# A change to a kernel

A Trainium2 kernel in raw Bass. Each change is traced through the code before it is run; then its result is given, and at the end why.

## The inputs

The reference program's inputs, by name, type and shape:

~~~text
L0_attn_x: float32 [4, 512, 128]
L0_attn_qkv_w: float32 [384, 128]
L0_attn_proj_w: float32 [128, 128]
L0_attn_proj_b: float32 [128]
L0_attn_slopes: float32 [16]
L0_ffn_w1_w: float32 [512, 128]
L0_ffn_w1_s: float32 [512]
L0_ffn_w2_w: float32 [512, 128]
L0_ffn_w2_s: float32 [512]
L0_ffn_h1_w: float32 [512, 512]
L0_ffn_h1_s: float32 [512]
L0_ffn_h2_w: float32 [512, 512]
L0_ffn_h2_s: float32 [512]
L0_ffn_w3_w: float32 [128, 512]
L0_ffn_w3_s: float32 [128]
L1_attn_ln_w: float32 [128]
L1_attn_ln_b: float32 [128]
L1_attn_proj_W: float32 [128, 128]
L1_attn_proj_b: float32 [128]
L1_attn_fconv_W: float32 [128, 128]
L1_attn_fconv_b: float32 [128]
L1_attn_bconv_W: float32 [128, 128]
L1_attn_bconv_b: float32 [128]
L1_attn_deltaBC_W: float32 [96, 128]
L1_attn_dt_W: float32 [128, 64]
L1_attn_dt_b: float32 [128]
L1_attn_A_log: float32 [128, 16]
L1_attn_D: float32 [128]
L1_ffn_w_router: float32 [8, 128]
L1_ffn_w_gate: float32 [256, 128]
L1_ffn_w_down: float32 [8, 128, 256]
L2_attn_Mq: float32 [128, 512]
L2_attn_Mk: float32 [128, 512]
L2_attn_Mv: float32 [128, 128]
L2_ffn_r1_w: float32 [64, 134]
L2_ffn_r1_b: float32 [64]
L2_ffn_r2_w: float32 [32, 64]
L2_ffn_w_up: float32 [32, 512, 128]
L2_ffn_w_down: float32 [32, 128, 256]
L2_ffn_a_up: float32 [16, 256, 128]
L2_ffn_a_down: float32 [16, 128, 128]
L3_attn_w_q: float32 [128, 128]
L3_attn_w_k: float32 [128, 128]
L3_attn_w_v: float32 [128, 128]
L3_attn_w_o: float32 [128, 128]
L3_ffn_gate_weight: float32 [8, 128]
L3_ffn_W1: float32 [8, 128, 512]
L3_ffn_b1: float32 [8, 512]
L3_ffn_W2: float32 [8, 512, 128]
L3_ffn_b2: float32 [8, 128]
L3_ffn_Ws1: float32 [128, 512]
L3_ffn_bs1: float32 [512]
L3_ffn_Ws2: float32 [512, 128]
L3_ffn_bs2: float32 [128]
~~~

## The kernel

This version passes the check below. Parts that the changes do not touch are left out, as marked.

~~~python
import concourse.bass as bass
from concourse import mybir
from contextlib import ExitStack
import numpy as np
F32 = mybir.dt.float32
BF16 = mybir.dt.bfloat16
I32 = mybir.dt.int32
U32 = mybir.dt.uint32
ALU = mybir.AluOpType
ACT = mybir.ActivationFunctionType
AX = mybir.AxisListType
B = 4
N = 512
T = B * N
C = 128
P = 128
TT = T // P
LN_EPS = 1e-5
START = 1
# ... lines 20 to 29 left out
    def sb(self, ctx, name, shape, dt=F32):
        return ctx.enter_context(self.nc.sbuf_tensor(name, shape, dt))
    def ps(self, ctx, name, shape, dt=F32):
# ... lines 33 to 57 left out
def layernorm_stage(core, xT, tag, out=None):
# ... lines 59 to 63 left out
    with ExitStack() as mem:
# ... lines 65 to 96 left out
        def _(dve):
            for i in range(B):
                dve.wait_ge(mean_ready, START + done + i + 1)
                nc.vector.tensor_tensor(centred[:, cols(i)], xT[:, cols(i)], mean[:, cols(i)],
                                        ALU.subtract).then_inc(centred_ready, 1)
# ... lines 102 to 104 left out
HEADS = 16
HD = C // HEADS
QT = N // P
KT = N // P
# ... lines 109 to 112 left out
GROUP = 4
GROUPS = HEADS // GROUP
LEAST_AT = 96
# ... lines 116 to 119 left out
def attention_stage(core, A, xT, tag, alibi):
    nc = core.nc
    stacks_dram = nc.dram_tensor(f"{tag}_stacks", (2, B, STACK, HEADS, N), BF16).ap()
    rows = LEAST_AT + LEAST_ROWS + (BIAS_ROWS if alibi else 0)
    with ExitStack() as mem:
        M = {"v": core.sb(mem, f"{tag}_v", [P, TT, C]),
             "wproj": core.sb(mem, f"{tag}_wproj", [C, C]),
             "bproj": core.sb(mem, f"{tag}_bproj", [C, 1]),
             "qs": core.sb(mem, f"{tag}_qs", [rows, HEADS, N], BF16),
             "ks": core.sb(mem, f"{tag}_ks", [rows, HEADS, N], BF16)}
# ... lines 130 to 135 left out
def project_and_split(core, A, xT, tag, stacks_dram, M):
    nc = core.nc
    qs, ks, v_all, wproj, bproj = M["qs"], M["ks"], M["v"], M["wproj"], M["bproj"]
# ... lines 139 to 157 left out
    with ExitStack() as mem:
# ... lines 159 to 161 left out
        qk = core.sb(mem, f"{tag}_qk", [C, 2, 2, N])
# ... lines 163 to 175 left out
        v_ps = core.ps(mem, f"{tag}_v_ps", [P, KT, C])
        block = mem.enter_context(core.block())
        @block.sync
        def _(sp):
# ... lines 180 to 187 left out
            for i in range(B):
                for done, last_part in ((high, 0), (middle, 1), (low, 2)):
                    sp.wait_ge(done, START + i + 1)
                    for s in range(len(Q_PARTS)):
                        for a, part in enumerate((Q_PARTS[s], K_PARTS[s])):
                            if part == last_part:
                                sp.dma_start(stacks_dram[a, i, s * HD:(s + 1) * HD].rearrange("d h t -> h d t"),
                                             parts[:, i % 2, a, part, :]).then_inc(stored[i % 2], 16)
            if alibi:
                for a, dst in enumerate((qs, ks)):
                    sp.wait_ge(rows_ready, START + 2 * B)
                    sp.dma_start(dst[LEAST_AT + LEAST_ROWS:, :, :], rows[:, a, :, :]).then_inc(rows_placed, 16)
# ... lines 200 to 203 left out
        def _(pe):
            pe.wait_ge(w_loaded, START + 16 * 4)
            for i in range(B):
# ... lines 207 to 213 left out
                for t in range(KT):
                    at = (i * KT + t) * P
# ... lines 216 to 219 left out
        def _(act):
            def copy_middle(i):
                act.wait_ge(rest, START + i + 1)
                nc.scalar.activation(parts[:, i % 2, :, 1, :], left[:, i % 2, :, :], ACT.Copy).then_inc(middle, 1)
            if alibi:
                act.wait_ge(slopes_loaded, START + 16 * 5)
            for i in range(B):
# ... lines 227 to 229 left out
                nc.scalar.activation(parts[:, i % 2, :, 0, :], qk[:, i % 2, :, :], ACT.Copy).then_inc(high, 1)
                act.wait_ge(v_ready, START + i + 1)
                nc.scalar.activation(v_all[:, i * KT:(i + 1) * KT, :], v_ps[:, :, :], ACT.Copy).then_inc(v_kept, 1)
                if i > 0:
                    copy_middle(i - 1)
                if alibi:
                    for h in range(i * PART_HEADS, (i + 1) * PART_HEADS):
                        nc.scalar.activation(bias[:, h, :], window[:, :], ACT.Copy, scale=slopes[:, h:h + 1])
            copy_middle(B - 1)
        @block.vector
        def _(dve):
# ... lines 241 to 245 left out
            nc.vector.memset(qs[0:LEAST_AT, :, :], 0.0)
            if alibi:
                dve.wait_ge(slopes_loaded, START + 16 * 5)
                then(nc.vector.tensor_scalar(slope_rest[:, :], slopes[:, :], 8.0, None, ALU.mult))
                for n in range(3):
                    then(nc.vector.tensor_copy(slope_part[:, n, :], slope_rest[:, :]))
                    then(nc.vector.tensor_copy(slope_parts[:, n, :], slope_part[:, n, :]))
                    then(nc.vector.tensor_tensor(slope_rest[:, :], slope_rest[:, :], slope_parts[:, n, :],
                                                 ALU.subtract))
# ... lines 255 to 262 left out
            for i in range(B):
# ... lines 264 to 272 left out
                nc.vector.tensor_tensor(qk[:, i % 2, :, :], prod[:, :, 0, :], prod[:, :, 1, :],
                                        ALU.add).then_inc(rotated, 1)
                if alibi:
                    mine = slice(i * PART_HEADS, (i + 1) * PART_HEADS)
# ... lines 277 to 281 left out
        def _(pool):
            def subtract_middle(i):
                pool.wait_ge(middle, START + i + 1)
                nc.gpsimd.tensor_tensor(parts[:, i % 2, :, 2, :], left[:, i % 2, :, :], parts[:, i % 2, :, 1, :],
                                        ALU.subtract).then_inc(low, 1)
            nc.gpsimd.memset(ks[0:LEAST_AT, :, :], 0.0)
            for i in range(B):
# ... lines 289 to 291 left out
                nc.gpsimd.tensor_tensor(left[:, i % 2, :, :], qk[:, i % 2, :, :], parts[:, i % 2, :, 0, :],
                                        ALU.subtract).then_inc(rest, 1)
                if i > 0:
                    subtract_middle(i - 1)
                if alibi:
                    pool.wait_ge(slope_step, START + SLOPES_SPLIT)
                    for n in range(3):
                        for h in range(i * PART_HEADS, (i + 1) * PART_HEADS):
                            nc.gpsimd.tensor_scalar(M["slopes_diag"][:, n, h, :], core.ident[:, :],
                                                    slope_parts[:, n, h:h + 1], None, ALU.mult)
            subtract_middle(B - 1)
def attend(core, A, xT, tag, stacks_dram, M):
    nc = core.nc
    qs, ks, v_all, wproj, bproj = M["qs"], M["ks"], M["v"], M["wproj"], M["bproj"]
    bias = M.get("bias")
    ROWS = qs.shape[0]
    U = GROUP * QT
    VPAD = 32
    stacks = [core.sem(f"{tag}_stack{g}_loaded") for g in range(GROUPS)]
    scores_ready = core.sem(f"{tag}_scores")
    least_ready = core.sem(f"{tag}_least")
    least_turned = core.sem(f"{tag}_least_turned")
    turn_read = core.sem(f"{tag}_turn_read")
    split_step = core.sem(f"{tag}_split_step")
    least_split = core.sem(f"{tag}_least_split")
# ... lines 317 to 323 left out
    values_ready = core.sem(f"{tag}_values")
# ... lines 325 to 330 left out
    with ExitStack() as mem:
        vpad = core.sb(mem, f"{tag}_vpad", [P, KT, HEADS, VPAD])
        minus = core.sb(mem, f"{tag}_minus", [LEAST_ROWS, HEADS, N], BF16)
        least = core.sb(mem, f"{tag}_least_sb", [P, 2, U])
        least_parts = core.sb(mem, f"{tag}_least_parts", [U, 2, LEAST_ROWS, P], BF16)
        least_rest = core.sb(mem, f"{tag}_least_rest", [U, P])
        probs = core.sb(mem, f"{tag}_probs_sb", [P, 4, 2, N])
        values = core.sb(mem, f"{tag}_values_sb", [P, GROUPS, N])
# ... lines 339 to 342 left out
        spacer = core.sb(mem, f"{tag}_spacer", [1, U])
        s_ps = [core.ps(mem, f"{tag}_s_ps{n}", [P, N]) for n in range(2)]
        t_ps = [core.ps(mem, f"{tag}_t_ps{n}", [P, 2, N]) for n in range(2)]
        o_ps = core.ps(mem, f"{tag}_o_ps", [P, N])
        tail_ps = core.ps(mem, f"{tag}_tail_ps", [P, N])
        block = mem.enter_context(core.block())
        def wait(engine, semaphore, value):
            if not isinstance(value, int) or value > 0:
                engine.wait_ge(semaphore, START + value)
        def has_scores(i):
            return not (isinstance(i, int) and i == B)
        def has_turned(i, g, lag=2):
            if isinstance(i, int):
                return 0 <= GROUPS * i + g - lag < GROUPS * B
            return True
        def before(i, g, lag):
            return (i, g - lag) if g >= lag else (i - 1, g - lag + GROUPS)
# ... lines 360 to 365 left out
        def _(sp):
            def load(g, batch):
                mine = slice(g * GROUP, (g + 1) * GROUP)
                for a, dst in enumerate((qs, ks)):
                    sp.dma_start(dst[0:STACK, mine, :], stacks_dram[a, batch, :, mine, :]).then_inc(stacks[g], 16)
            def steps(i, first=False, last=False):
                for g in range(GROUPS):
                    k = GROUPS * i + g
                    sp.wait_ge(least_split, START + k + 1)
                    for r in range(LEAST_ROWS):
                        sp.dma_start(qs[LEAST_AT + r:LEAST_AT + r + 1, g * GROUP:(g + 1) * GROUP, :]
                                     .rearrange("r h (t p) -> r (h t) p", p=P),
                                     least_parts[:, g % 2, r, :]).then_inc(least_placed[g % 2], 16)
                    if not (first if g < 2 else last):
                        sp.wait_ge(turned_ready, START + U * (k - 1))
                        load((g + 2) % GROUPS, i if g < 2 else i + 1)
            for g in range(GROUPS):
                load(g, 0)
            sp.wait_ge(minus_ready, START + 1)
            sp.dma_start(ks[LEAST_AT:LEAST_AT + LEAST_ROWS, :, :], minus[:, :, :]).then_inc(minus_placed, 16)
            steps(0, first=True)
            with sp.Fori(1, B - 1) as i:
                steps(i)
            steps(B - 1, last=True)
        @block.gpsimd
        def _(pool):
            nc.gpsimd.memset(minus[:, :, :], -1.0).then_inc(minus_ready, 1)
            nc.gpsimd.memset(vpad[:, :, :, :], 0.0).then_inc(v_cleared, 1)
            pool.wait_ge(v_cleared, START + 1)
# ... lines 395 to 401 stand in the diff
        @block.tensor
        def _(pe):
            def scores(i, g, n):
                k = GROUPS * i + g
                h, t = g * GROUP + n // QT, n % QT
                if n == 0:
                    pe.wait_ge(stacks[g], START + (i + 1) * 16 * LOADS)
# ... lines 409 to 415 stand in the diff
                pe.wait_ge(least_ready, START + U * (GROUPS * i + g + 1))
                nc.tensor.transpose(s_ps[g % 2][0:U, 0:P], least[:, g % 2, :], core.ident[:, :]) \
                    .then_inc(least_turned, 1)
            def turned(i, g, n):
                k = GROUPS * i + g
                h, t = g * GROUP + n % GROUP, n // GROUP
                if n == 0:
                    pe.wait_ge(least_placed[g % 2], START + 16 * LEAST_ROWS * (2 * i + g // 2 + 1))
                    if isinstance(i, int) and i == 0 and g == 0:
                        pe.wait_ge(minus_placed, START + 16)
                if n % 2 == 0:
                    wait(pe, probs_ready, U // 2 * k + n // 2 - 1)
                out = t_ps[n // 2 % 2]
                last = nc.tensor.matmul(out[:, n % 2, :], ks[0:ROWS, h, t * P:(t + 1) * P], qs[0:ROWS, h, :],
                                        start=True, stop=bias is None)
                if bias is not None:
                    for r in range(3):
# ... lines 433 to 448 stand in the diff
                if use < QT:
                    if use == 0:
                        pe.wait_ge(values_kept, START + GROUPS * (i + 1))
                    for g in range(GROUPS):
                        last = nc.tensor.transpose(tail_ps[:, g * P:(g + 1) * P], values[:, g, use * P:(use + 1) * P],
                                                   core.ident[:, :])
                elif use == QT:
                    for t in range(QT):
                        last = nc.tensor.transpose(tail_ps[:, t * P:(t + 1) * P], heads[:, t, :], core.ident[:, :])
                else:
                    last = nc.tensor.matmul(tail_ps[:, :], wproj[:, :], headsT[:, :], start=True, stop=True)
                last.then_inc(tail_written, 1)
            def steps(i):
                for g in range(GROUPS):
                    for n in range(U):
                        if has_scores(i):
# ... lines 465 to 486 stand in the diff
            def keep_values(i, g):
# ... lines 488 to 501 stand in the diff
                            nc.scalar.activation(headsT[:, :], tail_ps[:, :], ACT.Copy).then_inc(tail_read, 1)
            run(act, steps)
        @block.vector
        def _(dve):
            def least_of(i, g, n):
                k = GROUPS * i + g
                h, t = g * GROUP + n // QT, n % QT
                dve.wait_ge(scores_ready, START + U * k + n + 1)
                src = s_ps[(g + n) % 2][:, :]
                if bias is not None:
                    nc.vector.memset(spacer[:, n:n + 1], 0.0)
                    at = (QT - 1 - t) * P
                    nc.vector.tensor_tensor_reduce(
                        out=biased[:, n % 2, :], in0=src, in1=bias[:, h, at:at + N], scale=1.0, scalar=3.0e38,
                        op0=ALU.add, op1=ALU.min, accum_out=least[:, g % 2, n:n + 1]).then_inc(least_ready, 1)
# ... lines 517 to 534 stand in the diff
                nc.vector.reciprocal(inverse[:, t % 2, :], src[:, :, HD]).then_inc(inverse_ready, 1)
                dve.wait_ge(inverse_ready, START + QT * i + t + 1)
                nc.vector.tensor_tensor(heads[:, t, :].rearrange("p (h d) -> p h d", d=HD), src[:, :, 0:HD],
                                        spread(inverse[:, t % 2, :], HD), ALU.mult).then_inc(tail_read, 1)
            def add(i):
                dve.wait_ge(tail_written, START + TAIL * (i + 1))
                nc.vector.scalar_tensor_tensor(out=xT[:, cols(i)], in0=tail_ps[:, :], scalar=bproj[:, 0:1],
                                               in1=xT[:, cols(i)], op0=ALU.add, op1=ALU.add).then_inc(tail_read, 1)
            def steps(i):
                for g in range(GROUPS):
# ... lines 545 to 555 stand in the diff
                                add(i - 1)
            run(dve, steps)
HID = 512
HT = HID // P
def gated_mlp_stage(core, A, xT):
    nc = core.nc
    w_loaded = core.sem("f0_w_loaded")
    hidden_loaded = core.sem("f0_hidden_loaded")
    up_ready = core.sem("f0_up")
    silu_ready = core.sem("f0_silu")
    gated_ready = core.sem("f0_gated")
    hid1_ready = core.sem("f0_hid1")
    gelu1_ready = core.sem("f0_gelu1")
# ... lines 569 to 572 left out
    with ExitStack() as mem:
# ... lines 574 to 593 left out
        def _(pe):
# ... lines 595 to 601 left out
            def hidden(layer, src, ready):
                for m in range(HT):
                    for k in range(HT):
                        last = nc.tensor.matmul(hid_ps[m][:, :], wh[:, layer, k, m * P:(m + 1) * P], src[:, k, :],
# ... lines 606 to 694 left out
def ssm_prepare(core, A, xn, delta, du, ud, z, bc_parts, decay, select):
# ... lines 696 to 716 left out
    with ExitStack() as mem:
# ... lines 718 to 730 left out
        ps = [core.ps(mem, f"s_ps{n}", [P, T]) for n in range(2)]
# ... lines 732 to 739 left out
        def _(pe):
# ... lines 741 to 757 left out
            for r in range(BRANCHES):
                pe.wait_ge(left_ready, START + r + 1)
                rows = slice(r * DT_RANK, (r + 1) * DT_RANK)
                product(ps[r], wdt[rows, :], rank[rows, :], v_ps_ready)
        @block.scalar
        def _(act):
# ... lines 764 to 768 left out
            def softplus_terms(n):
                for r in range(BRANCHES):
                    src = ps[1 - r] if n == 0 else ps[r]
# ... lines 772 to 775 left out
                    nc.scalar.activation(v[:, r, :], src[:, :], ACT.Identity, bias=bias).then_inc(v_kept, 1)
                    nc.scalar.activation(e[:, r, :], src[:, :], ACT.Abs, bias=bias).then_inc(abs_ready, 1)
# ... lines 778 to 783 left out
            nc.scalar.activation(rank[:, :], ps[1][:, :], ACT.Copy).then_inc(rank_ready, 1)
            softplus_terms(1)
        @block.vector
        def _(dve):
# ... lines 788 to 795 left out
            for r in range(BRANCHES):
# ... lines 797 to 801 left out
                nc.vector.tensor_tensor(left[:, :], ps[r][0:3 * BC, :], bc_parts[:, r, :],
                                        ALU.subtract).then_inc(left_ready, 1)
# ... lines 804 to 809 left out
        def _(pool):
# ... lines 811 to 814 left out
            for r in range(BRANCHES):
# ... lines 816 to 819 left out
                nc.gpsimd.tensor_tensor(bc_parts[2 * BC:3 * BC, r, :], left[2 * BC:3 * BC, :],
                                        middle[2 * BC:3 * BC, :], ALU.subtract).then_inc(middle_ready, 1)
                pool.wait_ge(middle_ready, START + 3 * r + 3)
def ssm_scan(core, xT, delta, du, ud, z, bc_parts, decay, select):
    nc = core.nc
    RING, C_RING, B_RING = 4, 4, 3
# ... lines 826 to 837 left out
    with ExitStack() as mem:
# ... lines 839 to 850 left out
        def _(pe):
            with pe.Fori(0, B) as i:
                for s in range(STEPS + RING):
                    if s < STEPS:
                        r, n = divmod(s, STATES)
# ... lines 856 to 862 left out
                    if d >= 0:
# ... lines 864 to 866 left out
                        nc.tensor.matmul(y_ps[:, :], core.ident[:, :], hc[:, d % RING, :], start=(d == 0),
                                         stop=(d == STEPS - 1)).then_inc(summed, 1)
        @block.scalar
        def _(act):
            with act.Fori(0, B) as i:
                for s in range(STEPS):
                    r, n = divmod(s, STATES)
# ... lines 874 to 876 left out
                    nc.scalar.activation(bs[:, s % RING, :], b_ps[s % B_RING][:, :], ACT.Copy).then_inc(b_kept, 1)
                    if s == 0:
                        nc.scalar.activation(du_b[:, :, :], du[:, :, cols(i)], ACT.Copy).then_inc(du_kept, 1)
# ... lines 880 to 926 left out
def moe_route(core, A, xT, combine):
# ... lines 928 to 935 left out
    step = core.sem("m_step")
    with ExitStack() as mem:
# ... lines 938 to 975 left out
        def _(dve):
            done = [0]
            def then(instruction):
                instruction.then_inc(step, 1)
                done[0] += 1
                dve.wait_ge(step, START + done[0])
# ... lines 982 to 984 left out
            nc.vector.tensor_tensor(shifted[:, :, :], logits_ps[:, :, :], spread(most[:, :], E),
                                    ALU.subtract).then_inc(shifted_ready, 1)
# ... lines 987 to 1006 left out
            then(nc.vector.tensor_tensor(place[:, :, :], place[:, :, :], totals[:, :, :], ALU.subtract))
# ... lines 1008 to 1015 left out
def moe_experts(core, A, xT, combine):
# ... lines 1017 to 1025 left out
    step = core.sem("m_mix_step")
    turned = core.sem("m_turned")
    added = core.sem("m_added")
    with ExitStack() as mem:
# ... lines 1030 to 1043 left out
        def _(pe):
            pe.wait_ge(loaded, START + 32)
            with pe.Fori(0, B) as i:
# ... lines 1047 to 1051 left out
                for t in range(NT + 1):
                    if t < NT:
                        pe.wait_ge(step, START + (i * NT + max(t - 1, 0)) * E)
                        for half in range(E // PER_BANK):
                            out = y_ps[t % 2][:, half * PER_BANK:(half + 1) * PER_BANK, :]
                            for k in range(MOE_HT):
                                last = nc.tensor.matmul(out, hid[:, k, t * P:(t + 1) * P],
                                                        wd[:, k, half * 512:(half + 1) * 512],
# ... lines 1060 to 1063 left out
                    if t > 0:
                        pe.wait_ge(step, START + (i * NT + t) * E)
                        nc.tensor.transpose(t_ps[:, (t - 1) * P:t * P], mixed[:, (t - 1) % 2, :],
                                            core.ident[:, :]).then_inc(turned, 1)
# ... lines 1068 to 1075 left out
        def _(dve):
            with dve.Fori(0, B) as i:
                nc.vector.tensor_copy(weight[:, :, :], combine[:, bass.ds(i * NT, NT), :]).then_inc(combined, 1)
                dve.wait_ge(combined, START + i + 1)
                for t in range(NT):
                    dve.wait_ge(y_ready, START + NT * i + t + 1)
                    dve.wait_ge(turned, START + NT * i + max(t - 1, 0))
                    for e in range(E):
                        if e:
                            dve.wait_ge(step, START + (i * NT + t) * E + e)
# ... lines 1086 to 1091 left out
                        last.then_inc(step, 1)
                dve.wait_ge(turned, START + NT * (i + 1))
                nc.vector.tensor_tensor(xT[:, cols(i)], t_ps[:, :], xT[:, cols(i)], ALU.add).then_inc(added, 1)
QH = 8
QK = 64
VD = C // QH
HTOK = N // QH
KEY_TILES = QH * HTOK // P
VPAD = 32
QUNITS = QH * KEY_TILES
def query_softmax_stage(core, A, xT):
    nc = core.nc
    loaded = core.sem("q_loaded")
    cleared = core.sem("q_cleared")
# ... lines 1106 to 1111 left out
    scores_ready = core.sem("q_scores")
    most_ready = core.sem("q_most")
    probs_ready = core.sem("q_probs")
    inverse_ready = core.sem("q_inverse")
    scaled_ready = core.sem("q_scaled")
    out_ready = core.sem("q_out")
    out_kept = core.sem("q_out_kept")
    y_ready = core.sem("q_y")
    added = core.sem("q_added")
    RING = 3
    with ExitStack() as mem:
        wqk = core.sb(mem, "q_wqk", [C, 2, QH * QK])
        wv = core.sb(mem, "q_wv", [C, C])
# ... lines 1125 to 1131 stand in the diff
        sums = core.sb(mem, "q_sums", [P, QUNITS])
        inverse = core.sb(mem, "q_inv", [P, QUNITS])
        probs = core.sb(mem, "q_probs_sb", [P, 2, KEY_TILES, N])
        outs = core.sb(mem, "q_outs", [P, 2, N])
        p_ps = core.ps(mem, "q_p_ps", [P, 2, N])
        s_ps = [core.ps(mem, f"q_s_ps{n}", [P, N]) for n in range(RING)]
        o_ps = core.ps(mem, "q_o_ps", [P, 2, N])
        y_ps = core.ps(mem, "q_y_ps", [P, N])
        block = mem.enter_context(core.block())
        PAIRS = QH // 2
        def by_head(ap):
            return ap.rearrange("p (h k) -> p h k", h=QH)
        @block.sync
        def _(sp):
            for dst, name in ((wqk[:, :, :], "q_wqk"), (wv[:, :], "q_wv"), (place[:, :, :], "q_place")):
                sp.dma_start(dst, A[name]).then_inc(loaded, 16)
# ... lines 1148 to 1156 stand in the diff
                for n in range(2 * PAIRS):
                    if n >= 2:
                        pe.wait_ge(kept_act, START + 2 * PAIRS * i + n - 1)
                        pe.wait_ge(kept_dve, START + 2 * PAIRS * i + n - 1)
                    a, b = divmod(n, PAIRS)
                    nc.tensor.matmul(p_ps[:, n % 2, :], wqk[:, a, b * P:(b + 1) * P], xb[:, :],
                                     start=True, stop=True).then_inc(proj_ready, 1)
                pe.wait_ge(kept_act, START + 2 * PAIRS * (i + 1))
                pe.wait_ge(kept_dve, START + 2 * PAIRS * (i + 1))
                for h in range(QH):
                    last = nc.tensor.matmul(p_ps[:, h // 4, (h % 4) * P:(h % 4 + 1) * P],
                                            xd[:, h, :, :], wv[:, :], start=True, stop=True)
                last.then_inc(v_ps_ready, 1)
                def scores(u):
                    h, t = divmod(u, KEY_TILES)
                    pe.wait_ge(probs_ready, START + i * QUNITS + max(u - RING + 1, 0))
                    nc.tensor.matmul(s_ps[u % RING][:, :], qk[:, 1, h, 2 * t:2 * t + 2, :], qk[:, 0, h, :, :],
                                     start=True, stop=True).then_inc(scores_ready, 1)
                def outputs(h):
                    if h == 0:
                        pe.wait_ge(out_kept, START + 2 * i)
                    pe.wait_ge(scaled_ready, START + i * QH + h + 1)
                    tok = slice(h * HTOK, (h + 1) * HTOK)
                    for half in range(2):
                        for t in range(KEY_TILES):
                            for b in range(4):
                                j = half * 4 + b
                                last = nc.tensor.matmul(o_ps[b * VPAD:(b + 1) * VPAD, half, tok],
                                                        vs[:, h % 2, t * QH + j, :],
                                                        probs[:, h % 2, t, j * HTOK:(j + 1) * HTOK],
                                                        start=(t == 0), stop=(t == KEY_TILES - 1))
                    last.then_inc(out_ready, 1)
                for h in range(QH + 1):
                    if h < QH:
# ... lines 1191 to 1193 left out
                        outputs(h - 1)
                pe.wait_ge(out_kept, START + 2 * i + 2)
                pe.wait_ge(added, START + i)
                for g in range(2):
                    last = nc.tensor.matmul(y_ps[:, :], place[:, g, :], outs[:, g, :], start=(g == 0), stop=(g == 1))
                last.then_inc(y_ready, 1)
        @block.scalar
        def _(act):
            with act.Fori(0, B) as i:
                act.wait_ge(v_ps_ready, START + i)
                nc.scalar.activation(xb[:, :], xT[:, cols(i)], ACT.Copy).then_inc(x_copied, 1)
                act.wait_ge(out_ready, START + QH * i)
# ... lines 1206 to 1212 stand in the diff
                                     p_ps[0:QK, :, :].rearrange("p a (b t s d) -> p t s (a b) d", b=4, s=2,
                                                                d=VD)[:, :, 0, :, :],
                                     ACT.Copy).then_inc(v_kept, 1)
                for u in range(QUNITS):
                    act.wait_ge(most_ready, START + i * QUNITS + u + 1)
                    h, t = divmod(u, KEY_TILES)
                    if t == 0:
                        act.wait_ge(out_ready, START + QH * i + max(h - 1, 0))
                    nc.scalar.activation(probs[:, h % 2, t, :], s_ps[u % RING][:, :], ACT.Exp,
                                         bias=most[:, u:u + 1], accum_out=sums[:, u:u + 1]).then_inc(probs_ready, 1)
                for g in range(2):
                    if g == 0:
                        act.wait_ge(out_ready, START + QH * (i + 1))
                        act.wait_ge(y_ready, START + i)
# ... lines 1227 to 1233 stand in the diff
                    last = nc.vector.tensor_copy(xd[:, :, a, :], xb[:, :].rearrange("p (h k) -> p h k", h=QH))
                last.then_inc(x_copied, 1)
# ... lines 1236 to 1242 stand in the diff
                                      p_ps[QK:P, :, :].rearrange("p a (b t s d) -> p t s (a b) d", b=4, s=2,
                                                                 d=VD)[:, :, 1, :, :]).then_inc(v_kept, 1)
                dve.wait_ge(v_kept, START + 2 * i + 2)
                for h in range(QH):
                    for t in range(KEY_TILES):
                        u = h * KEY_TILES + t
                        dve.wait_ge(scores_ready, START + i * QUNITS + u + 1)
                        nc.vector.tensor_reduce(most[:, u:u + 1], s_ps[u % RING][:, :], axis=AX.X, op=ALU.max,
                                                negate=True).then_inc(most_ready, 1)
                    dve.wait_ge(probs_ready, START + i * QUNITS + (h + 1) * KEY_TILES)
                    us = slice(h * KEY_TILES, (h + 1) * KEY_TILES)
                    nc.vector.reciprocal(inverse[:, us], sums[:, us]).then_inc(inverse_ready, 1)
                    dve.wait_ge(inverse_ready, START + i * QH + h + 1)
                    dve.wait_ge(out_ready, START + i * QH + max(h - 1, 0))
                    nc.vector.tensor_tensor(
                        vs[:, h % 2, :, 0:VD].rearrange("p (t h) d -> p t h d", h=QH), v[:, :, :, :],
                        inverse[:, us].unsqueeze(2).unsqueeze(3).to_broadcast([P, KEY_TILES, QH, VD]),
# ... lines 1260 to 1272 left out
def sparse_stage(core, A, xT):
# ... lines 1274 to 1278 left out
    with ExitStack() as mem:
# ... lines 1280 to 1285 left out
        with core.block() as block:
            @block.sync
            def _(sp):
                for dst, name in ((wu[:, :, :], "x_wu"), (wau[:, :, :], "x_wau"), (wd[:, :, :, :], "x_wd"),
                                  (wad[:, :, :], "x_wad")):
                    half = dst.shape[1] // 2
                    for n in range(2):
                        sp.dma_start(dst[:, n * half:(n + 1) * half], A[name][:, n * half:(n + 1) * half]) \
# ... lines 1294 to 1301 left out
def sparse_stats(core, A, xT, xt, hT):
# ... lines 1303 to 1314 left out
    step = core.sem("x_stats_step")
    with ExitStack() as mem:
# ... lines 1317 to 1335 left out
        def _(pe):
            for t in range(TT):
                nc.tensor.transpose(a_ps[:, t * P:(t + 1) * P], xT[:, t * P:(t + 1) * P],
                                    core.ident[:, :]).then_inc(turned, 1)
# ... lines 1340 to 1342 left out
            for t in range(TT):
                last = nc.tensor.transpose(b_ps[:, t * P:(t + 1) * P], stats[:, t, :], core.ident[:, :])
# ... lines 1345 to 1351 left out
        def _(act):
            for i in range(B):
                act.wait_ge(turned, START + (TT // B) * (i + 1))
                nc.scalar.activation(xt[:, 4 * i:4 * i + 4, :].rearrange("p t c -> p (t c)"), a_ps[:, cols(i)],
                                     ACT.Copy).then_inc(kept, 1)
# ... lines 1357 to 1361 left out
            nc.scalar.activation(statsT[:, :], b_ps[:, :], ACT.Copy).then_inc(stats_kept, 1)
# ... lines 1363 to 1370 left out
        def _(dve):
            done = [0]
            def then(instruction):
                instruction.then_inc(step, 1)
                done[0] += 1
                dve.wait_ge(step, START + done[0])
            def reduce(out, src, op):
                return nc.vector.tensor_reduce(out, src, axis=AX.X, op=op)
# ... lines 1379 to 1381 left out
            then(nc.vector.tensor_tensor(centred[:, :, :], xt[:, :, :], spread(stats[:, :, 0], C), ALU.subtract))
# ... lines 1383 to 1396 left out
def sparse_route(core, A, xt, hT, weight, slot, slots_dram, results_dram, dispatched):
# ... lines 1398 to 1410 left out
    step = core.sem("x_step")
    with ExitStack() as mem:
# ... lines 1413 to 1417 left out
        probs = core.sb(mem, "x_probs", [P, TT, E])
# ... lines 1419 to 1445 left out
        def _(pe):
# ... lines 1447 to 1451 left out
            for t in range(TT):
                last = nc.tensor.transpose(turn_ps[:, t * P:(t + 1) * P], score[:, t, :], core.ident[:, :])
            last.then_inc(score_turned, 1)
            pe.wait_ge(place_ready, START + 1)
            for t in range(TT):
                last = nc.tensor.transpose(place_ps[:, t, :], placeT[:, t * P:(t + 1) * P], core.ident[0:E, 0:E])
            last.then_inc(place_turned, 1)
        @block.scalar
        def _(act):
            act.wait_ge(shifted_ready, START + 1)
            nc.scalar.activation(probs[:, :, :], score[:, :, :], ACT.Exp).then_inc(exp_ready, 1)
# ... lines 1463 to 1475 left out
        def _(dve):
            done = [0]
            def then(instruction):
                instruction.then_inc(step, 1)
                done[0] += 1
                dve.wait_ge(step, START + done[0])
# ... lines 1482 to 1484 left out
            nc.vector.tensor_tensor(score[:, :, :], logits_ps[:, :, :], spread(most[:, :], E),
                                    ALU.subtract).then_inc(shifted_ready, 1)
            dve.wait_ge(exp_ready, START + 1)
            then(nc.vector.tensor_reduce(total[:, :], probs[:, :, :], axis=AX.X, op=ALU.add))
            then(nc.vector.reciprocal(total[:, :], total[:, :]))
            then(nc.vector.tensor_tensor(probs[:, :, :], probs[:, :, :], spread(total[:, :], E), ALU.mult))
            for t in range(TT):
                last = nc.vector.max(top[:, t, :], probs[:, t, :])
            then(last)
            for t in range(TT):
                last = nc.vector.max_index(index[:, t, :], top[:, t, :], probs[:, t, :])
# ... lines 1496 to 1502 left out
            then(nc.vector.tensor_tensor(score[:, :, :], probs[:, :, :], mask[:, :, :], ALU.mult))
# ... lines 1504 to 1532 left out
def sparse_experts(core, slots_dram, results_dram, wu, wd, wau, wad, w_loaded):
    nc = core.nc
    E, G, CAP = X_EXPERTS, X_GROUPS, X_CAP
# ... lines 1536 to 1547 left out
    with ExitStack() as mem:
# ... lines 1549 to 1565 left out
        def _(sp):
# ... lines 1567 to 1571 left out
            for n in range(4):
                some = slice(n * E // 4, (n + 1) * E // 4)
# ... lines 1574 to 1578 left out
        def _(pe):
            for n in range(TURNS):
# ... lines 1581 to 1583 left out
                for t in range(4):
                    last = nc.tensor.transpose(t_ps[n % 2][:, t * P:(t + 1) * P], slots[:, 4 * n + t, :],
                                               core.ident[:, :])
# ... lines 1587 to 1589 left out
            def up(n):
# ... lines 1591 to 1594 left out
                src = slotsT[:, first * CAP:(first + count) * CAP]
                tiles = 2 if e is None else 2 * JT
                for m in range(tiles):
                    w = wau[:, g, m * P:(m + 1) * P] if e is None else wu[:, e, m * P:(m + 1) * P]
                    last = nc.tensor.matmul(up_ps[n % 3][:, m * count * CAP:(m + 1) * count * CAP], w, src,
# ... lines 1600 to 1650 left out
def sparse_combine(core, xT, results_dram, weight, slot):
# ... lines 1652 to 1657 left out
    with ExitStack() as mem:
# ... lines 1659 to 1683 left out
        def _(pe):
            for t in range(TT):
                pe.wait_ge(mixed, START + t + 1)
                nc.tensor.transpose(y_ps[:, t * P:(t + 1) * P], y[:, t, :], core.ident[:, :]).then_inc(turned, 1)
# ... lines 1688 to 1701 left out
def choice_route(core, A, xT, gateT, w1, w2, w_loaded):
# ... lines 1703 to 1714 left out
    step = core.sem("c_step")
# ... lines 1716 to 1718 left out
    with ExitStack() as mem:
# ... lines 1720 to 1736 left out
        before = core.sb(mem, "c_before", [P, E])
# ... lines 1738 to 1752 left out
        def _(pe):
# ... lines 1754 to 1765 left out
            for t in range(TT):
                last = nc.tensor.transpose(turn_ps[:, t * P:(t + 1) * P], scores[:, t, :], core.ident[:, :])
            last.then_inc(gate_turned, 1)
        @block.scalar
        def _(act):
# ... lines 1771 to 1773 left out
            nc.scalar.activation(gateT[:, :], turn_ps[:, :], ACT.Copy)
        @block.vector
        def _(dve):
            done = [0]
            def then(instruction):
                instruction.then_inc(step, 1)
                done[0] += 1
                dve.wait_ge(step, START + done[0])
# ... lines 1782 to 1784 left out
            nc.vector.tensor_tensor(shifted[:, :, :], logits_ps[:, :, :], spread(most[:, :], E),
                                    ALU.subtract).then_inc(shifted_ready, 1)
# ... lines 1787 to 1807 left out
            least = threshold[:, :].bitcast(F32)
            nc.vector.tensor_scalar(scratch, flat, least, None, ALU.is_gt, ALU.add,
                                    accum_out=count[:, :]).then_inc(count_ready, 1)
            nc.vector.tensor_scalar(equal[:, :, :], scores[:, :, :], least, None, ALU.is_equal).then_inc(equal_ready, 1)
# ... lines 1812 to 1819 left out
            then(nc.vector.tensor_tensor_scan(before[:, :], core.ones_row[:, 0:E], places[:, TT - 1, :], 0.0,
                                              ALU.mult, ALU.add))
            then(nc.vector.tensor_tensor(before[:, :], before[:, :], places[:, TT - 1, :], ALU.subtract))
            then(nc.vector.tensor_tensor(places[:, :, :], places[:, :, :], totals[:, :, :], ALU.subtract))
            then(nc.vector.tensor_tensor(places[:, :, :], places[:, :, :], prefix_ps[:, :, :], ALU.add))
            then(nc.vector.tensor_tensor(places[:, :, :], places[:, :, :],
                                         before[:, :].unsqueeze(1).to_broadcast([P, TT, E]), ALU.add))
# ... lines 1827 to 1830 left out
def choice_experts(core, A, xT, gateT, w1, w2, w_loaded):
    nc = core.nc
    E = CH_EXPERTS
    RING = 3
# ... lines 1835 to 1842 left out
    with ExitStack() as mem:
# ... lines 1844 to 1859 left out
        def _(pe):
            pe.wait_ge(loaded, START + 64)
            pe.wait_ge(w_loaded, START + 32)
            with pe.Fori(0, B) as i:
# ... lines 1864 to 1874 left out
                def down(e):
                    if e < E:
                        pe.wait_ge(gated_ready, START + i * E + e + 1)
                        src = gated
                    else:
                        pe.wait_ge(gelu_ready, START + (i + 1) * PER)
                        src = hid
                    if e == 0:
                        pe.wait_ge(added, START + i)
                    for k in range(CH_HT):
                        last = nc.tensor.matmul(y_ps[:, :], w2[:, e, k, :], src[:, e % 2, k, :],
# ... lines 1886 to 1932 left out
def lay_attention0(I):
    L = {}
    half = HD // 2
    qkv = I["L0_attn_qkv_w"]
    angles = 1.0 / np.power(np.float32(10000.0), np.arange(0, HD, 2, dtype=np.float32) / np.float32(HD))
    L |= lay_attention("a0", qkv[:C], qkv[C:2 * C], qkv[2 * C:], I["L0_attn_proj_w"],
                       [(d + half) % HD for d in range(HD)],
                       rope_tables(angles, ([d % half for d in range(HD)], [-1] * half + [1] * half)))
# ... lines 1941 to 1945 left out
    for j in range(PAIRS_OF_TILES):
# ... lines 1947 to 1949 left out
        for part in range(3):
            r = 9 * j + 3 * part
            for n, distance in enumerate((past - past % 2, past % 2)):
                which[r + n, 0, 3] = which[r + n, 1, part] = 1.0
                pattern[r + n, 0], pattern[r + n, 1] = distance, here
            which[r + 2, 0, part] = which[r + 2, 1, 3] = 1.0
# ... lines 1956 to 1969 left out
    S = {k[8:]: a for k, a in I.items() if k.startswith("L1_attn_")}
# ... lines 1971 to 1986 left out
def lay_query_softmax(I):
# ... lines 1988 to 1990 left out
    place = np.zeros((4, VPAD, 2, 2, 4, VD), np.float32)
    for j in range(QH):
# ... lines 1993 to 1998 left out
    S = {k[7:]: a for k, a in I.items() if k.startswith("L2_ffn_")}
# ... lines 2000 to 2010 left out
def lay_attention3(I):
    L = {}
    half = HD // 2
    angles = np.power(np.float32(10000.0), np.float32(2.0) * np.arange(half, dtype=np.float32) / np.float32(HD))
    L |= lay_attention("a3", I["L3_attn_w_q"], I["L3_attn_w_k"], I["L3_attn_w_v"], I["L3_attn_w_o"],
                       [d ^ 1 for d in range(HD)],
                       rope_tables(angles, ([d // 2 for d in range(HD)], [-1, 1] * half)))
# ... lines 2018 to 2048 left out
def network(nc, A, out):
    with ExitStack() as ctx:
        core = Core(nc, ctx)
        xT = core.sb(ctx, "xT", [C, T])
        core.ident = core.sb(ctx, "ident", [P, P])
        core.avg = core.sb(ctx, "avg", [P, P])
        core.eps = core.sb(ctx, "eps", [P, 1])
        core.one = core.sb(ctx, "one", [P, 1])
        core.ones_row = core.sb(ctx, "ones_row", [P, N])
        loaded = core.sem("x_loaded")
        zeroed = core.sem("ident_zeroed")
        with core.block() as block:
# ... lines 2061 to 2065 left out
            def _(pool):
# ... lines 2067 to 2070 left out
                nc.gpsimd.memset(core.ident[:, :], 0.0).then_inc(zeroed, 1)
                pool.wait_ge(zeroed, START + 1)
                nc.gpsimd.affine_select(out=core.ident[:, :], in_=core.ident[:, :], compare_op=ALU.not_equal,
# ... lines 2074 to 2096 left out
~~~

## The check

Each version is built for the chip and then run in the instruction-level simulator with its race detector on. The run must end, and the outputs must be finite and agree with the reference within bounds. A version can fail by a data race, a semaphore race, a deadlock, NaN or inf, wrong values, a read of memory that it has not written, or a refusal by the build. The simulator fills memory that was never written with NaN and refuses most reads of bytes that still belong to an earlier tile. The race detector takes semaphore waits and drains, with what follows from them, as order. Queue order serves between TensorE's matmuls and transposes, except in the row-tile case below; on another engine it does not order a compute instruction's write after an earlier compute instruction's read, whatever the distance. It also counts as data races, when nothing orders them, two engines on one PSUM bank and 32-partition quadrant, reads included; two matmuls from different row tiles of one tiling mode into one bank and quadrant; and two Pool instructions in which different Q7 cores both read or both write the same 16 partitions, the cores being counted from each operand's start partition. A wait on an engine's compute instruction covers its earlier compute instructions. Most reads of SBUF or PSUM bytes last written under another tensor's name are refused, padding included.

## Change 1, to the kernel above

~~~diff
--- before.py
+++ after.py
@@ -395,7 +395,7 @@
             nc.gpsimd.memset(vpad[:, :, :, HD:HD + 1], 1.0).then_inc(v_cleared, 1)
             pool.wait_ge(v_cleared, START + 2)
             with pool.Fori(0, B) as i:
-                pool.wait_ge(values_ready, START + KT * GROUPS * i)
+                pool.wait_ge(values_ready, START + 2 * KT * GROUPS * i)
                 nc.gpsimd.tensor_copy(vpad[:, :, :, 0:HD].rearrange("p k h d -> p (k h) d"),
                                       v_all[:, bass.ds(i * KT, KT), :].rearrange("p k (h d) -> p (k h) d", d=HD)) \
                     .then_inc(v_ready, 1)
@@ -409,7 +409,7 @@
                 if n == 1:
                     wait(pe, turn_read, k)
                 else:
-                    wait(pe, least_ready, U * k + max(n - 1, 0))
+                    wait(pe, least_ready, U * k + n - 1)
                 nc.tensor.matmul(s_ps[(g + n) % 2][:, :], qs[0:LEAST_AT, h, t * P:(t + 1) * P], ks[0:LEAST_AT, h, :],
                                  start=True, stop=True).then_inc(scores_ready, 1)
             def turn_least(i, g):
@@ -433,16 +433,17 @@
                         last = nc.tensor.matmul(out[:, n % 2, t * P:(t + 1) * P], M["slopes_diag"][:, r, h, :],
                                                 M["steps"][:, :], start=False, stop=(r == 2))
                 last.then_inc(turned_ready, 1)
-            def sum_values(i, g, t):
+            def sum_values(i, g, t, half):
                 k = GROUPS * i + g
+                queries = slice(half * N // 2, (half + 1) * N // 2)
                 pe.wait_ge(probs_ready, START + U // 2 * k + 2 * t + 2)
-                if t == 0:
+                if t == 0 and half == 0:
                     pe.wait_ge(v_ready, START + i + 1)
                     wait(pe, values_kept, k)
                 for h in range(GROUP):
                     pair = 2 * t + h // 2
-                    last = nc.tensor.matmul(o_ps[h * VPAD:(h + 1) * VPAD, :], vpad[:, t, g * GROUP + h, :],
-                                            probs[:, pair % 4, h % 2, :], start=(t == 0), stop=(t == KT - 1))
+                    last = nc.tensor.matmul(o_ps[h * VPAD:(h + 1) * VPAD, queries], vpad[:, t, g * GROUP + h, :],
+                                            probs[:, pair % 4, h % 2, queries], start=(t == 0), stop=(t == KT - 1))
                 last.then_inc(values_ready, 1)
             def tail(i, use):
                 wait(pe, tail_read, TAIL * i + use)
@@ -465,22 +466,22 @@
                             scores(i, g, n)
                         if has_turned(i, g):
                             turned(*before(i, g, 2), n)
-                        if n == 2 and has_turned(i, g, 3):
-                            sum_values(*before(i, g, 3), KT - 1)
-                        if n % 4 == 2 and n > 2 and has_turned(i, g):
-                            sum_values(*before(i, g, 2), n // 4 - 1)
-                        if g == 2 and n in (5, 8, 11, 14) and has_turned(i, 0, 1):
-                            tail(i - 1, (n - 5) // 3)
-                        if g == 3 and n in (2, 8) and has_turned(i, 0, 1):
+                        if n == 0 and has_turned(i, g, 1):
+                            turn_least(*before(i, g, 1))
+                        if n in (2, 4) and has_turned(i, g, 3):
+                            sum_values(*before(i, g, 3), KT - 1, n // 4)
+                        if n % 2 == 0 and n >= 6 and has_turned(i, g):
+                            sum_values(*before(i, g, 2), (n - 6) // 4, n // 2 % 2 == 0)
+                        if g == 2 and n in (6, 9, 12, 15) and has_turned(i, 0, 1):
+                            tail(i - 1, (n - 6) // 3)
+                        if g == 3 and n in (3, 8) and has_turned(i, 0, 1):
                             tail(i - 1, QT + n // 8)
-                    if has_scores(i):
-                        turn_least(i, g)
             run(pe, steps)
         @block.scalar
         def _(act):
             def exps(i, g, j):
                 k = GROUPS * i + g
-                wait(act, values_ready, KT * k + j // 2 - 1)
+                wait(act, values_ready, 2 * (KT * k + j // 2 - 1))
                 act.wait_ge(turned_ready, START + U * k + 2 * j + 2)
                 nc.scalar.activation(probs[:, j % 4, :, :], t_ps[j % 2][:, :, :], ACT.Exp,
                                      scale=-1.0).then_inc(probs_ready, 1)
@@ -488,14 +489,14 @@
                 k = GROUPS * i + g
                 if g == 0:
                     wait(act, tail_written, TAIL * (i - 1) + QT)
-                act.wait_ge(values_ready, START + KT * (k + 1))
+                act.wait_ge(values_ready, START + 2 * KT * (k + 1))
                 nc.scalar.activation(values[:, g, :], o_ps[:, :], ACT.Copy).then_inc(values_kept, 1)
             def steps(i):
                 for g in range(GROUPS):
                     for j in range(U // 2):
                         if has_turned(i, g):
                             exps(*before(i, g, 2), j)
-                        if j == 1 and has_turned(i, g, 3):
+                        if j == 2 and has_turned(i, g, 3):
                             keep_values(*before(i, g, 3))
                         if g == 3 and j == 2 and has_turned(i, 0, 1):
                             act.wait_ge(tail_written, START + TAIL * (i - 1) + QT + 1)
@@ -517,18 +518,22 @@
                 else:
                     nc.vector.tensor_reduce(least[:, g % 2, n:n + 1], src, axis=AX.X,
                                             op=ALU.min).then_inc(least_ready, 1)
-            def split_least(i, g):
+            def split_least(i, g, n):
                 k = GROUPS * i + g
                 src = s_ps[g % 2][0:U, 0:P]
                 part = [least_parts[:, g % 2, r, :] for r in range(LEAST_ROWS)]
-                dve.wait_ge(least_turned, START + k + 1)
-                nc.vector.tensor_copy(part[0], src).then_inc(split_step, 1)
-                dve.wait_ge(split_step, START + 2 * k + 1)
-                nc.vector.tensor_tensor(least_rest[:, :], src, part[0], ALU.subtract).then_inc(turn_read, 1)
-                dve.wait_ge(turn_read, START + k + 1)
-                nc.vector.tensor_copy(part[1], least_rest[:, :]).then_inc(split_step, 1)
-                dve.wait_ge(split_step, START + 2 * k + 2)
-                nc.vector.tensor_tensor(part[2], least_rest[:, :], part[1], ALU.subtract).then_inc(least_split, 1)
+                if n == 0:
+                    dve.wait_ge(least_turned, START + k + 1)
+                    nc.vector.tensor_copy(part[0], src).then_inc(split_step, 1)
+                if n == 1:
+                    dve.wait_ge(split_step, START + 2 * k + 1)
+                    nc.vector.tensor_tensor(least_rest[:, :], src, part[0], ALU.subtract).then_inc(turn_read, 1)
+                if n == 2:
+                    dve.wait_ge(turn_read, START + k + 1)
+                    nc.vector.tensor_copy(part[1], least_rest[:, :]).then_inc(split_step, 1)
+                if n == 3:
+                    dve.wait_ge(split_step, START + 2 * k + 2)
+                    nc.vector.tensor_tensor(part[2], least_rest[:, :], part[1], ALU.subtract).then_inc(least_split, 1)
             def normalise(i, t):
                 src = tail_ps[:, :].rearrange("p (h d) -> p h d", d=VPAD)
                 dve.wait_ge(tail_written, START + TAIL * i + t + 1)
@@ -545,11 +550,12 @@
                     for n in range(U):
                         if has_scores(i):
                             least_of(i, g, n)
-                        if n == 0 and has_turned(i, g, 1):
-                            split_least(*before(i, g, 1))
+                        if n < 2 and has_turned(i, g, 1):
+                            for step in ((0, 1, 2), (3,))[n]:
+                                split_least(*before(i, g, 1), step)
                         if has_turned(i, 0, 1):
-                            if g == 2 and n in (7, 10, 13):
-                                normalise(i - 1, (n - 7) // 3)
+                            if g == 2 and n in (8, 11, 14):
+                                normalise(i - 1, (n - 8) // 3)
                             if g == 3 and n == 1:
                                 normalise(i - 1, QT - 1)
                             if g == 3 and n == 11:
@@ -1125,7 +1131,7 @@
         place = core.sb(mem, "q_place", [P, 2, C])
         xb = core.sb(mem, "q_xb", [C, N])
         xd = core.sb(mem, "q_xd", [C, QH, 2, HTOK])
-        qk = core.sb(mem, "q_qk", [QK, 2, QH, QH, HTOK])
+        qk = core.sb(mem, "q_qk", [P, 2, QH, QH, HTOK])
         v = core.sb(mem, "q_v", [P, KEY_TILES, QH, VD])
         vs = core.sb(mem, "q_vs", [P, 2, KEY_TILES * QH, VPAD])
         most = core.sb(mem, "q_most_sb", [P, QUNITS])
@@ -1148,9 +1154,12 @@
         @block.gpsimd
         def _(pool):
             nc.gpsimd.memset(vs[:, :, :, :], 0.0).then_inc(cleared, 1)
+            pool.wait_ge(cleared, START + 1)
+            nc.gpsimd.memset(qk[QK:P, :, :, :, :], 0.0).then_inc(cleared, 1)
         @block.tensor
         def _(pe):
             pe.wait_ge(loaded, START + 48)
+            pe.wait_ge(cleared, START + 2)
             with pe.Fori(0, B) as i:
                 pe.wait_ge(x_copied, START + 2 * i + 2)
                 pe.wait_ge(v_kept, START + 2 * i)
@@ -1206,7 +1215,7 @@
                 for n in range(2 * PAIRS):
                     act.wait_ge(proj_ready, START + 2 * PAIRS * i + n + 1)
                     a, b = divmod(n, PAIRS)
-                    nc.scalar.activation(qk[:, a, :, 2 * b, :], by_head(p_ps[0:QK, n % 2, :]), ACT.Copy,
+                    nc.scalar.activation(qk[0:QK, a, :, 2 * b, :], by_head(p_ps[0:QK, n % 2, :]), ACT.Copy,
                                          scale=QK ** -0.5 if a == 0 else 1.0).then_inc(kept_act, 1)
                 act.wait_ge(v_ps_ready, START + i + 1)
                 nc.scalar.activation(v[0:QK, :, :, :].rearrange("p t h d -> p t h d"),
@@ -1227,7 +1236,7 @@
                     nc.scalar.activation(outs[:, g, :], o_ps[:, g, :], ACT.Copy).then_inc(out_kept, 1)
         @block.vector
         def _(dve):
-            dve.wait_ge(cleared, START + 1)
+            dve.wait_ge(cleared, START + 2)
             with dve.Fori(0, B) as i:
                 dve.wait_ge(x_copied, START + 2 * i + 1)
                 for a in range(2):
@@ -1236,7 +1245,7 @@
                 for n in range(2 * PAIRS):
                     dve.wait_ge(proj_ready, START + 2 * PAIRS * i + n + 1)
                     a, b = divmod(n, PAIRS)
-                    nc.vector.tensor_scalar(qk[:, a, :, 2 * b + 1, :], by_head(p_ps[QK:P, n % 2, :]),
+                    nc.vector.tensor_scalar(qk[0:QK, a, :, 2 * b + 1, :], by_head(p_ps[QK:P, n % 2, :]),
                                             QK ** -0.5 if a == 0 else 1.0, None, ALU.mult).then_inc(kept_dve, 1)
                 dve.wait_ge(v_ps_ready, START + i + 1)
                 nc.vector.tensor_copy(v[QK:P, :, :, :],
~~~

### Trace

1. The diff, in order.
 - Pool in `attend`: the `values_ready` multiplier doubles.
 - `scores`: `U * k + max(n - 1, 0)` becomes `U * k + n - 1` (banks `s_ps[0..1]`).
 - `sum_values`: gains `half`, writes 256 columns of `o_ps`.
 - PE `steps`: new places for `turn_least`, `sum_values`, `tail`.
 - `exps` and `keep_values`: doubled counts. `keep_values` moves to j == 2.
 - `split_least`: cut into four steps. `normalise` moves by one n.
 - `query_softmax_stage`: `qk` grows from QK to P partitions. Its upper half is memset, `cleared` reaches 2, and the writers name `qk[0:QK]`.

2. Pool wait: `START + 2 * KT * GROUPS * i` is 32 per batch (KT = 4, GROUPS = 4). It guards the overwrite of `vpad`. It matches one increment for each (t, half) pair if every pair is called. That count is taken up in step 5.

3. `scores`: U = GROUP * QT = 16, bank `s_ps[(g + n) % 2]`. First trip, k = 0: n = 0 gives value -1, so the helper emits no wait, and nobody has used the bank. n = 2 waits for `least_ready` 1, meaning n = 0 has been read, and n = 2 has bank 0 like n = 0. This closes inside a group.
 At the boundary, does `U * k - 1` cover the bank's last reader? For g = 0, n = 15 the bank is 15 % 2 = 1. For g = 1, n = 0 the bank is 1 % 2 = 1, the same one, because g enters the parity and 16 is even. The new wait is `least_ready` >= START + 15, which `least_of(0, 0, 14)` satisfies. `least_of(0, 0, 15)` reads `s_ps[1]` and is the sixteenth increment. Nothing in this wait puts the new matmul after it.

4. Could another PE wait between scores(0,0,15) and scores(0,1,0) close it? At i = 0, g = 0, n = 15, `has_turned(0, 0)` is 0 <= -2, false, and no sum or tail applies. At g = 1, n = 0 comes `pe.wait_ge(stacks[1], START + 16 * LOADS)`. Those loads are issued by `for g in range(GROUPS): load(g, 0)` before any `least_split` wait, so they carry nothing from VectorE. Formerly `turn_least(i, g)` stood at the group's end with `least_ready, START + U * (k + 1)`, and `max` itself asked for 16. Now `turn_least` comes after scores(g, 0), so its wait arrives too late.
 Later groups are the same. For g = 3, the `stacks[3]` load of the same batch follows `least_split` of group 1, not the last least of group 2. The matmul of 512 columns therefore writes bank 1 while or before `tensor_reduce` or `tensor_tensor_reduce` reads it. The Trainium skill's PSUM page says such a write against a VectorE read in one bank and quadrant is an unarbitrated collision. This one is open.

5. `sum_values` calls per group. Condition `n % 2 == 0 and n >= 6`: n = 6 gives t = 0, half 0; n = 8 gives t = 0, half 1; n = 10 and 12 give t = 1, halves 0 and 1; n = 14 gives t = 2, half 0. In the next group n = 2 and 4 give t = 3, halves 0 and 1. That is seven calls, with t = 2, half 1 absent. `keep_values` wants `2 * KT * (k + 1)` = 8 for k = 0. In k = 1, `exps` at j = 2 wants 2 * (4 + 0) = 8, and it stands before `keep_values` on ScalarE. PE supplies 7, and its next sum, k = 1 t = 0 half 0, first waits for `values_kept` 1. Each side waits on the other, so on a chip the run would stop in group g = 3 of batch 0.

6. Written-bits of `o_ps`: t = 0 half 1 has `start=True` after t = 0 half 0. The PSUM page says the first matmul's flag clears bits over the whole 2 KiB bank in the written quadrants. So t = 1 half 0 with `start=False` overwrites columns 0..255 and loses t = 0 there. On a chip this would give wrong values.

7. `turn_least` for k - 1 writes `s_ps[(g - 1) % 2]`, bank of n = 14. It waits for all 16 leasts, and scores(g, 1) waits for `turn_read` k before reusing that bank. `least[:, (g - 1) % 2]` is not rewritten until group g + 1. This closes.

8. `split_least`: VectorE runs least_of(k, 0), then steps 0, 1, 2, then least_of(k, 1), then step 3. PE issues scores(k, 0) and the transpose first, so `least_turned` k arrives. `turn_read` rises in step 1, before VectorE needs scores(k, 1). No cycle. The final group is served at i = B, g = 0, since `has_turned(B, 0, 1)` is 15 < 16.

9. Tail moves: PE places at n = 6, 9, 12, 15 and VectorE at n = 8, 11, 14, then g = 3 n = 1. Each `normalise` follows its tail in the n order. `tail(i - 1, QT)` at g = 3, n = 3 follows `normalise` at n = 1, so no cycle appears.

10. `qk`: rows QK..127 are zeroed by Pool under the same name, ordered by `cleared` = 2 for PE and VectorE. ScalarE and VectorE write only rows 0..63, disjoint from the memset. The VectorE input starts at partition 64 in PSUM and the output at 0, with a single tensor input. Both matmul operands now cover 128 rows, whose upper products are 0 * 0. Growth is 128 columns' worth of padding already reserved on all partitions, so space does not change.

11. Weighing: the bank reuse at the first group boundary (batch 0, k = 1) is unordered on every schedule and comes first. On a chip the missing eighth increment stops the run two groups later, and the cleared bits would spoil values after that. The forecast is a data race on `s_ps[1]` between the matmul of scores(0, 1, 0) and the read in `least_of(0, 0, 15)`. The hang is the runner-up, should the detector's report not precede it.

Verdict before the run: it fails with a data race (chance of passing: 2 in 100).

### Result

The version failed with a data race.

~~~text
PsumBankConflict: PSUM bank conflict (core 0): PE WRITE(a0_s_ps1) and the earlier DVE READ(a0_s_ps1) both use PSUM bank 1, partitions 0-31, and nothing orders them: the earlier instruction is DVE instruction #92 and engine PE is only synchronized with DVE instructions through #90.
Prior Instruction I-2655 : DVE TENSOR_TENSOR_REDUCE_ADD_MIN out=[dt.float32@a0_biased_set+512:[[1024, 128], [1, 512]], dt.float32@a0_least_sb_set+15:[[32, 128], [1, 1]]] in=[dt.float32@a0_s_ps1_set:[[512, 128], [1, 512]], dt.float32@a0_bias_set+2688:[[14336, 128], [1, 512]], 300000000000000000000000000000000000000, 1] isa_opcode=174 verify=True op_name=TENSOR_TENSOR_REDUCE_ADD_MIN rd1_en=True subdim=0 shape=CustomDveShape.TTSS imm2=0.0 row=1 perf_max=0 stateful=False 
Current Instruction I-732 :  PE Matmult wait:S[a0_least]>=16 out=[dt.float32@a0_s_ps1_set:[[512, 128], [1, 512]]] in=[dt.bfloat16@a0_ks_set+2048:[[8192, 96], [1, 512]], dt.bfloat16@a0_qs_set+2048:[[8192, 96], [1, 128]]] start_tensor_calc=True stop_tensor_calc=True tile_size=(128, 128) tile_position=(0, 0)  update:S[a0_scores]++1
~~~

## Trying a fix

Steps 3 and 4: I-732 waits for a0_least >= 16, START + 15; I-2655, writing least column 15, is increment sixteen. `max` must return: both operands' banks alternate across groups. Steps 5 and 6 need mending too: the eighth `sum_values` call and one `start` per bank.

~~~diff
--- before.py
+++ after.py
@@ -410,5 +410,5 @@
                     wait(pe, turn_read, k)
                 else:
-                    wait(pe, least_ready, U * k + n - 1)
+                    wait(pe, least_ready, U * k + max(n - 1, 0))
                 nc.tensor.matmul(s_ps[(g + n) % 2][:, :], qs[0:LEAST_AT, h, t * P:(t + 1) * P], ks[0:LEAST_AT, h, :],
                                  start=True, stop=True).then_inc(scores_ready, 1)
@@ -444,5 +444,6 @@
                     pair = 2 * t + h // 2
                     last = nc.tensor.matmul(o_ps[h * VPAD:(h + 1) * VPAD, queries], vpad[:, t, g * GROUP + h, :],
-                                            probs[:, pair % 4, h % 2, queries], start=(t == 0), stop=(t == KT - 1))
+                                            probs[:, pair % 4, h % 2, queries], start=(t == 0 and half == 0),
+                                            stop=(t == KT - 1))
                 last.then_inc(values_ready, 1)
             def tail(i, use):
@@ -469,6 +470,6 @@
                         if n == 0 and has_turned(i, g, 1):
                             turn_least(*before(i, g, 1))
-                        if n in (2, 4) and has_turned(i, g, 3):
-                            sum_values(*before(i, g, 3), KT - 1, n // 4)
+                        if n in (0, 2, 4) and has_turned(i, g, 3):
+                            sum_values(*before(i, g, 3), (n + 10) // 4, n // 2 % 2 == 0)
                         if n % 2 == 0 and n >= 6 and has_turned(i, g):
                             sum_values(*before(i, g, 2), (n - 6) // 4, n // 2 % 2 == 0)
~~~

At n = 0 PE now waits for every least of the previous group. The call at n = 0 supplies t = 2, half 1, before `turned` at n = 4 needs `exps` j = 0, so eight increments arrive without a cycle. Half 1 at t = 0 finds cleared bits and overwrites. The remaining risk is a count in left-out lines or the simulator's treatment of that unflagged first write; both look small. Chance of passing: 88 in 100.

The patched version stopped with an error in the simulator.

~~~text
RuntimeError: I-946: start=False matmul into a0_o_ps outside an open accumulation group in that PSUM bank (none started, already stopped, or the data belongs to another group): missing start=True?
~~~

### A second try, on top of the first

The bank conflict is no longer reported, but the first patch fell short on `o_ps`. I-946 is a `start=False` matmul into a0_o_ps that the simulator places in no open group. The message does not name the call: it is t = 3, half 1, after half 0 carried `stop=True`. The cut by query columns put that `stop=True` ahead of half 1 in one bank and quadrant. A repair likely must give every accumulation its own `start` without clearing another's bits. Halving by heads does so: each head owns 32 partitions, one quadrant, so heads 0, 1 and then 2, 3 keep all 512 columns, with the accumulation order of the passing kernel. Two calls and two increments for each t remain.

~~~diff
--- before.py
+++ after.py
@@ -436,14 +436,12 @@
             def sum_values(i, g, t, half):
                 k = GROUPS * i + g
-                queries = slice(half * N // 2, (half + 1) * N // 2)
                 pe.wait_ge(probs_ready, START + U // 2 * k + 2 * t + 2)
                 if t == 0 and half == 0:
                     pe.wait_ge(v_ready, START + i + 1)
                     wait(pe, values_kept, k)
-                for h in range(GROUP):
+                for h in range(half * GROUP // 2, (half + 1) * GROUP // 2):
                     pair = 2 * t + h // 2
-                    last = nc.tensor.matmul(o_ps[h * VPAD:(h + 1) * VPAD, queries], vpad[:, t, g * GROUP + h, :],
-                                            probs[:, pair % 4, h % 2, queries], start=(t == 0 and half == 0),
-                                            stop=(t == KT - 1))
+                    last = nc.tensor.matmul(o_ps[h * VPAD:(h + 1) * VPAD, :], vpad[:, t, g * GROUP + h, :],
+                                            probs[:, pair % 4, h % 2, :], start=(t == 0), stop=(t == KT - 1))
                 last.then_inc(values_ready, 1)
             def tail(i, use):
~~~

Each quadrant of `o_ps` again holds one group, opened at t = 0 and stopped at t = 3, and no flag touches another head. Half 0 still takes the `v_ready` and `values_kept` waits ahead of half 1 in the PE queue, so the eight increments and all doubled counts stand. What remains is a fault that the simulator error hid, in the moved tail steps or in `query_softmax_stage`; the recounted waits show none. Chance of passing: 91 in 100.

The patched version passed the check.

The run confirms the three mends together, none alone; the patched version was not run on a chip. It cures the fault: the wait for the sixteenth least supplies just the missing order. It gives up the cut by query columns and any overlap of a group's first `scores` with that read. `turn_least` could instead stand at the group's end again. That form was not run. "one `start` per bank" should read per bank and quadrant. "both operands' banks alternate across groups" is wrong: `qs` and `ks` lie in SBUF. The bank in question is that of the output, `s_ps[(g + n) % 2]`, and n = 15 of one group and n = 0 of the next share it. In the second try, "must give every accumulation its own `start`" is too wide: the first patch fell short by half 0's `stop=True` at t = 3, ahead of half 1. On the chip the first patch's flags would be sound, since half 1 at t = 0 overwrites where half 0's `start` left the bits clear.

## Why change 1 failed

The check and the Trainium skill's PSUM page give the rule: a TensorE write and a VectorE read of one bank and quadrant must be ordered. Before, `max` and `turn_least` at the group's end supplied that. For this kernel's matmuls the simulator adds a second: `start=False` needs an open group. On a chip the skill page gives status 1004 and mostly wrong read data for such a collision.

The trace in hindsight. Steps 3 and 4 decided it.

Step 10 is false in "Growth is 128 columns' worth of padding": `qk` grows by 64 partitions and by no bytes per partition, which stay at 2 * 8 * 8 * 64 fp32 values, 32 KiB.

Step 4's "`stacks[3]` load of the same batch follows `least_split` of group 1" is false for batch 0, where that load is issued before the steps; the race stands either way.

Step 11 has the order wrong in "would spoil values after that": on a chip the call for t = 1, half 0 overwrites columns 0..255 at g = 2, n = 10, before the stop at g = 3, n = 6.

Step 5 recounts correctly: seven calls, eight needed. Step 6's cleared bits agree with the PSUM page, but changing the `start` flag alone did not satisfy the simulator. Neither the stop nor the lost sums showed in a run; the patched version has neither fault. Its pass agrees with the closings of steps 7 to 9 and with the ordering in step 10.

To carry over. When a change loosens a count on a ping-pong PSUM bank or moves a later wait past a group boundary, compute the bank index and the last reader across that boundary, not only inside the group.
